# Mixture phase: part of the combine-weight blocks loaded as plain rows and transposed on the tensor engine through the hidden-transpose PSUM bank

A Trainium2 kernel in raw Bass, reviewed for correctness before it was run.

## The reference

~~~python
import numpy as np
import jax
import jax.numpy as jnp
def _softmax(x, axis=-1):
    return jax.nn.softmax(x, axis=axis)
def _gelu(x):
    return jax.nn.gelu(x, approximate=True)
def _silu(x):
    return jax.nn.silu(x)
def _sigmoid(x):
    return jax.nn.sigmoid(x)
def _layernorm(x, axis=-1, eps=1e-05):
    m = jnp.mean(x, axis=axis, keepdims=True)
    v = jnp.var(x, axis=axis, keepdims=True)
    return (x - m) / jnp.sqrt(v + eps)
def _scatter_add(tgt, idx, src, axis=0):
    return tgt.at[idx].add(src)
def _segment_sum(src, seg, n):
    return jax.ops.segment_sum(src, seg, n)
kernel_name = 'mk_gnn_ffn_d1_gnn_r8_961ee9'
def setup_inputs(seed: int=0):
    np.random.seed(seed)
    _w = jnp.asarray
    def _rec_inputs():
        import jax
        import jax.numpy as jnp
        _gk = jax.random.key(seed)
        x = -0.0001126 + 1 * jax.random.normal(jax.random.fold_in(_gk, 1), (6250, 768), jnp.float32)
        src = jax.random.randint(jax.random.fold_in(_gk, 2), (100000,), 0, 6250, jnp.int32)
        dst = jnp.minimum((6250 * jax.random.uniform(jax.random.fold_in(_gk, 3), (100000,)) ** 2.0).astype(jnp.int32), 49999)
        _o = jnp.argsort(dst, stable=True)
        src = src[_o]
        dst = dst[_o]
        return (x, src, dst)
    x, src, dst = _rec_inputs()
    def _L0_gnn_setup():
        import jax, jax.numpy as jnp
        import numpy as np
        N_NODES = 1250
        D = 768
        N_EDGES = 20000
        def gcn_conv(x, W, b, src, dst, n_nodes):
            h = x @ W
            deg = jax.ops.segment_sum(jnp.ones_like(dst, dtype=h.dtype), dst, num_segments=n_nodes)
            dinv = jnp.where(deg > 0, jax.lax.rsqrt(deg), 0.0)
            norm = dinv[src] * dinv[dst]
            msgs = h[src] * norm[:, None]
            out = jax.ops.segment_sum(msgs, dst, num_segments=n_nodes)
            return out + b
        def add_self_loops(edge_index, n_nodes):
            loop = jnp.arange(n_nodes, dtype=edge_index.dtype)
            src = jnp.concatenate([edge_index[0], loop])
            dst = jnp.concatenate([edge_index[1], loop])
            return (src, dst)
        key = jax.random.key(seed)
        k1, k2, k3, k4 = jax.random.split(key, 4)
        x = jax.random.normal(k1, (N_NODES, D), dtype=jnp.float32)
        edge_index = jax.random.randint(k2, (2, N_EDGES), 0, N_NODES, dtype=jnp.int32)
        glorot = float(np.sqrt(6.0 / (D + D)))
        W1 = jax.random.uniform(k3, (D, D), jnp.float32, -glorot, glorot)
        W2 = jax.random.uniform(k4, (D, D), jnp.float32, -glorot, glorot)
        b1 = jnp.zeros((D,), jnp.float32)
        b2 = jnp.zeros((D,), jnp.float32)
        return {'x': x, 'W1': W1, 'b1': b1, 'W2': W2, 'b2': b2, 'edge_index': edge_index}
    _L0_gnn_all = _L0_gnn_setup()
    _L0_gnn_in = {k: v for k, v in _L0_gnn_all.items() if k in ('W1', 'b1', 'W2', 'b2')}
    del _L0_gnn_all
    def _L0_ffn_setup():
        import jax, jax.numpy as jnp
        import numpy as np
        B, L, D = (4, 1024, 768)
        E, S, H = (32, 32, 384)
        EPS = 1e-12
        def _l2norm(v, axis):
            n = jnp.sqrt(jnp.sum(v * v, axis=axis, keepdims=True))
            return v / jnp.maximum(n, EPS)
        key = jax.random.key(seed)
        ks = jax.random.split(key, 6)
        x = jax.random.normal(ks[0], (B, L, D), dtype=jnp.float32)
        phi = jax.random.normal(ks[1], (D, E, S), dtype=jnp.float32) / np.sqrt(D)
        scale = jnp.ones((1,), dtype=jnp.float32)
        w1 = jax.random.normal(ks[2], (E, D, H), dtype=jnp.float32) / np.sqrt(D)
        b1 = jax.random.normal(ks[3], (E, H), dtype=jnp.float32) * 0.01
        w2 = jax.random.normal(ks[4], (E, H, D), dtype=jnp.float32) / np.sqrt(H)
        b2 = jax.random.normal(ks[5], (E, D), dtype=jnp.float32) * 0.01
        return {'x': x, 'phi': phi, 'scale': scale, 'w1': w1, 'b1': b1, 'w2': w2, 'b2': b2}
    _L0_ffn_all = _L0_ffn_setup()
    _L0_ffn_in = {k: v for k, v in _L0_ffn_all.items() if k in ('phi', 'scale', 'w1', 'b1', 'w2', 'b2')}
    del _L0_ffn_all
    return {'x': x, 'src': src, 'dst': dst, 'L0_gnn_W1': _L0_gnn_in['W1'], 'L0_gnn_b1': _L0_gnn_in['b1'], 'L0_gnn_W2': _L0_gnn_in['W2'], 'L0_gnn_b2': _L0_gnn_in['b2'], 'L0_ffn_phi': _L0_ffn_in['phi'], 'L0_ffn_scale': _L0_ffn_in['scale'], 'L0_ffn_w1': _L0_ffn_in['w1'], 'L0_ffn_b1': _L0_ffn_in['b1'], 'L0_ffn_w2': _L0_ffn_in['w2'], 'L0_ffn_b2': _L0_ffn_in['b2']}
def reference(x, src, dst, L0_gnn_W1, L0_gnn_b1, L0_gnn_W2, L0_gnn_b2, L0_ffn_phi, L0_ffn_scale, L0_ffn_w1, L0_ffn_b1, L0_ffn_w2, L0_ffn_b2):
    import jax
    import jax.numpy as jnp
    def _L0_gnn_ref(x, W1, b1, W2, b2, edge_index):
        import jax, jax.numpy as jnp
        import numpy as np
        N_NODES = 1250
        D = 768
        N_EDGES = 20000
        def gcn_conv(x, W, b, src, dst, n_nodes):
            h = x @ W
            deg = jax.ops.segment_sum(jnp.ones_like(dst, dtype=h.dtype), dst, num_segments=n_nodes)
            dinv = jnp.where(deg > 0, jax.lax.rsqrt(deg), 0.0)
            norm = dinv[src] * dinv[dst]
            msgs = h[src] * norm[:, None]
            out = jax.ops.segment_sum(msgs, dst, num_segments=n_nodes)
            return out + b
        def add_self_loops(edge_index, n_nodes):
            loop = jnp.arange(n_nodes, dtype=edge_index.dtype)
            src = jnp.concatenate([edge_index[0], loop])
            dst = jnp.concatenate([edge_index[1], loop])
            return (src, dst)
        n = x.shape[0]
        src, dst = add_self_loops(edge_index, n)
        h = gcn_conv(x, W1, b1, src, dst, n)
        h = jax.nn.relu(h)
        out = gcn_conv(h, W2, b2, src, dst, n)
        return out
    def _L0_ffn_ref(x, phi, scale, w1, b1, w2, b2):
        import jax, jax.numpy as jnp
        import numpy as np
        B, L, D = (4, 1024, 768)
        E, S, H = (32, 32, 384)
        EPS = 1e-12
        def _l2norm(v, axis):
            n = jnp.sqrt(jnp.sum(v * v, axis=axis, keepdims=True))
            return v / jnp.maximum(n, EPS)
        b, l, d = x.shape
        xn = _l2norm(x, axis=2)
        phin = scale * _l2norm(phi, axis=0)
        logits = jnp.einsum('bld,des->bles', xn, phin)
        d_w = jax.nn.softmax(logits, axis=-1)
        c_w = jax.nn.softmax(logits.reshape(b, l, E * S), axis=-1)
        slots = jnp.einsum('bld,bles->besd', xn, d_w)
        h = jax.nn.gelu(jnp.einsum('besd,edh->besh', slots, w1) + b1[:, None, :], approximate=False)
        eo = jnp.einsum('besh,ehd->besd', h, w2) + b2[:, None, :]
        eo = eo.reshape(b, E * S, d)
        return jnp.einsum('bkd,blk->bld', eo, c_w)
    edge_index = jnp.stack([src, dst])
    x = x + _L0_gnn_ref(_layernorm(x, axis=-1), L0_gnn_W1, L0_gnn_b1, L0_gnn_W2, L0_gnn_b2, edge_index)
    x = x + _L0_ffn_ref(_layernorm(x, axis=-1)[None], L0_ffn_phi, L0_ffn_scale, L0_ffn_w1, L0_ffn_b1, L0_ffn_w2, L0_ffn_b2)[0]
    return x
_drawn_inputs = setup_inputs
def setup_inputs(seed=0):
    import zlib
    import numpy as np
    out = dict(_drawn_inputs(seed))
    spreads = {'L0_gnn_b1': (0.0, 0.1), 'L0_gnn_b2': (0.0, 0.1)}
    factors = {'L0_ffn_phi': 64.0, 'L0_ffn_b1': 48.344, 'L0_ffn_b2': 32.079}
    for name, (base, spread) in spreads.items():
        noise = np.random.default_rng([zlib.crc32(name.encode()), seed]).standard_normal(out[name].shape)
        drawn = base * np.exp(spread * noise) if base else spread * noise
        out[name] = jnp.asarray(drawn.astype(out[name].dtype))
    for name, factor in factors.items():
        out[name] = (out[name] * factor).astype(out[name].dtype)
    return out
~~~

## The kernel before

This version passed the check below.

Parts that the change does not touch are left out, as marked.

~~~python
from contextlib import ExitStack
import concourse.bass as bass
from concourse import mybir
F32 = mybir.dt.float32
F16 = mybir.dt.float16
I32 = mybir.dt.int32
ALU = mybir.AluOpType
ACT = mybir.ActivationFunctionType
AX_X = mybir.AxisListType.X
P = 128
N = 6250
D = 768
E = 100000
DC = D // P
NBR = (N + P - 1) // P
NB = 50
TAIL = N - (NBR - 1) * P
ET = (E + P - 1) // P
EF = E // P
QC = 7
CT = 17
CW = 18
NT = NBR * CT
ACCS = 4
ZERO_ACC = 2
SPARE_ACC = 3
NOWHERE = 200
FAR = 4096.0
HT = 16
NX = 32
NS = 32
K = NX * NS
H = 384
HC = H // P
KC = K // P
GB = 3
G = P // NS
EPS_LN = 1e-5
EPS_L2 = 1e-12
XS = 2.0 ** 10
AS = 2.0 ** -8
US = 2.0 ** 10
PS = 2.0 ** 14
TOP = 2.0 ** 14
# ... lines 45 to 74 left out
def gnn_ffn(nc, x, src, dst, W1, b1, W2, b2, phi, scale, w1, eb1, w2, eb2, out):
    src_pad = nc.dram_tensor("src_pad", (QC * P, P), I32).ap()
    dst_pad = nc.dram_tensor("dst_pad", (QC * P, P), I32).ap()
    tab_dram = nc.dram_tensor("tab_dram", (QC * P, 4), I32).ap()
    table1 = nc.dram_tensor("table1", (NBR * P, 2 * D), F16).ap()
    table2 = nc.dram_tensor("table2", (NBR * P, 2 * D), F16).ap()
    x_pad = nc.dram_tensor("x_pad", (NBR * P, D), F32).ap()
    x2_dram = nc.dram_tensor("x2_dram", (NBR * P, D), F32).ap()
    part_dram = nc.dram_tensor("part_dram", (NBR * P, D), F32).ap()
    cw_dram = nc.dram_tensor("cw_dram", (NBR * P, 2 * K), F16).ap()
    with ExitStack() as top:
        def sb(name, shape, dt):
            return top.enter_context(nc.sbuf_tensor(name, shape, dt))
# ... lines 88 to 105 left out
        w_in = [nc.alloc_semaphore(f"w_in{q}") for q in range(2)]
# ... lines 107 to 109 left out
        w1_in = [nc.alloc_semaphore(f"w1_in{q}") for q in range(2 * G)]
        w2_in = [nc.alloc_semaphore(f"w2_in{q}") for q in range(G)]
# ... lines 112 to 114 left out
        with ExitStack() as mid:
            phi_h = phi_mem[:, 0:DC * K].rearrange("p (c k) -> p c k", c=DC)
            phi_l = phi_mem[:, DC * K:2 * DC * K].rearrange("p (c k) -> p c k", c=DC)
            brow2 = mid.enter_context(nc.sbuf_tensor("brow2", [P, D], F32))
            scl = mid.enter_context(nc.sbuf_tensor("scl", [P, 1], F32))
            with ExitStack() as conv:
                def sbc(name, shape, dt):
                    return conv.enter_context(nc.sbuf_tensor(name, shape, dt))
# ... lines 123 to 128 left out
            xn_mem = mid.enter_context(nc.sbuf_tensor("xn_mem", [P, (XN - 2) * 2 * D], F16))
            dw_mem = mid.enter_context(nc.sbuf_tensor("dw_mem", [P, DW * 2 * K], F16))
# ... lines 131 to 135 left out
def prepare(nc, x, src, dst, src_pad, dst_pad, tab_dram, x_pad, acc, dloc, idx, tab, dinv, dinv_as,
            lnf, lnb, valid, ident16, iota_x, table1, W1, W2, w_in):
    with ExitStack() as ctx:
        sems = phase_semaphores(nc, ctx)
        def sem(name):
            sems.append(nc.alloc_semaphore(name))
            return sems[-1]
        def sb(name, shape, dt):
            return ctx.enter_context(nc.sbuf_tensor(name, shape, dt))
        def ps(name, shape, dt):
            return ctx.enter_context(nc.psum_tensor(name, shape, dt))
        TR = 6
        WB = DC * K // D
        XCH = 7
        AHEAD = 32
# ... lines 151 to 623 left out
def first_layer(nc, table, table2, w_in, b1, b2, phi, scale, Ws, brow, brow2, inv, out2, idx, dloc, tab, dinv, dinv_as, dinv_s2,
                dinv_g, phi_h, phi_l, scl, phi_f, phi_mem, ident16, iota_x, rows_mem, sums_mem, misc_mem):
    with ExitStack() as ctx:
        sems = phase_semaphores(nc, ctx)
        def sem(name):
            sems.append(nc.alloc_semaphore("a_" + name))
            return sems[-1]
        def sb(name, shape, dt):
            return ctx.enter_context(nc.sbuf_tensor("a_" + name, shape, dt))
# ... lines 633 to 646 left out
        SQ_AT = 4
        NORM_AT = SQ_AT + DC + 2
        RECIP_AT = NORM_AT + 1
        NR = 4
        UNIT_AT = RECIP_AT + NR
        HIGH_AT = UNIT_AT + DC
# ... lines 653 to 676 left out
        part = ctx.enter_context(nc.psum_tensor("a_part", [P, 2 * 1024], F32))
        ps_t = ctx.enter_context(nc.psum_tensor("a_ps_t", [P, 2, 1024], F16))
        ps_o = ctx.enter_context(nc.psum_tensor("a_ps_o", [P, 1024], F32))
# ... lines 680 to 696 left out
        with nc.Block() as block:
# ... lines 698 to 727 left out
            def _(act):
                def wipe():
                    for at in (0, 1024):
                        nc.scalar.activation(part[:, at:at + D], zeros[:, :].to_broadcast([P, D]), ACT.Copy).then_inc(wiped, 1)
                def phi_parts(i):
                    c = i - SQ_AT
                    if 0 <= c < DC:
# ... lines 735 to 737 left out
                        wait(act, sqp_sum, c - 2)
                        nc.scalar.activation(norm if c == 0 else sq[c % 2], phi_f[:, c, :], ACT.Square).then_inc(sqp_r, 1)
                    c = i - HIGH_AT
                    if 0 <= c < DC:
                        act.wait_ge(unit, DC)
                        nc.scalar.activation(phi_h[:, c, :], phi_f[:, c, :], ACT.Copy, scale=US).then_inc(hip, 1)
                act.wait_ge(cleared, 1)
                wipe()
# ... lines 746 to 751 left out
                nc.scalar.activation(sqw, Wf2, ACT.Square).then_inc(sq2_r, 1)
                act.wait_ge(scaled, 1)
                nc.scalar.activation(flat(W1s[0]), Wf1, ACT.Copy, scale=sc1[:, 0:1]).then_inc(hi1, 1)
                for i in range(NBR + 1):
                    if i < NBR:
                        b = own_block(act, tab, i)
                        a = own_sum(act, tab, i)
                        act.wait_ge(based, 2 * i + 1)
                        nc.scalar.activation(acc_rows(a), zeros[:, :].to_broadcast([P, D]), ACT.Copy).then_inc(zeroed, 1)
                        act.wait_ge(evicted, i + 1)
                        wipe()
                        act.wait_ge(owned, i + 1)
                        wait(act, v_turned, i)
                        nc.scalar.activation(v2[:, 0, :], tmp[:, :], ACT.Copy, scale=dinv_as[:, bass.ds(b, 1)]).then_inc(v_hi, 1)
                        if i == 0:
                            act.wait_ge(col_part, 1)
                            nc.scalar.activation(flat(W2s[0]), Wf2, ACT.Copy, scale=sc2[:, 0:1]).then_inc(hi2, 1)
                            act.wait_ge(bound_r, 1)
                            nc.scalar.activation(top2[:, :], top2[:, :], ACT.Sqrt).then_inc(bound_s, 1)
                    j = i - 1
                    if j >= 0:
# ... lines 773 to 775 left out
                        wait(act, stored[j % 2], 16 * (j // 2))
                        nc.scalar.activation(stage[:, j % 2, 0:D], ps_o[:, 0:D], ACT.Copy, scale=out2[:, 0:1]).then_inc(t_hi, 1)
                    if i == NORM_AT - 1:
                        act.wait_ge(normed, 1)
                        nc.scalar.activation(norm, ps_s[:, 0:K], ACT.Sqrt).then_inc(rooted, 1)
                    if i < NBR:
                        act.wait_ge(v_turned, i + 1)
                        wait(act, prod2, i)
                        nc.scalar.activation(vT[:, 0, :], ps_t[:, 0, 0:D], ACT.Copy).then_inc(vt_hi, 1)
                        phi_parts(i)
                        act.wait_ge(biased, i + 1)
# ... lines 787 to 789 left out
                        act.wait_ge(prod1, i + 1)
                        nc.scalar.activation(vT[:, 0, :], ps_t[:, 0, 0:D], ACT.Copy).then_inc(ht_hi, 1)
            @block.vector
            def _(v):
# ... lines 794 to 797 left out
                def weight_maxima():
                    v.wait_ge(w1_in, 16 * DC)
                    v.tensor_reduce(mx[:, 0:1], Wf1, AX_X, ALU.max, apply_absolute_value=True).then_inc(maxed, 1)
                    v.wait_ge(w2_in, 16 * DC)
                    v.tensor_reduce(mx[:, 1:2], Wf2, AX_X, ALU.max, apply_absolute_value=True).then_inc(maxed, 1)
                def weight_scales():
                    v.wait_ge(b_in, 16)
# ... lines 805 to 812 left out
                    power_scale(nc, v, link, wm[:, 1:2], pw[:, :], sc2[:, :], out2[:, :], TOP)
                    v.nop().then_inc(scaled, 1)
                    link(v.tensor_scalar(inv[:, :], inv[:, :], 1.0 / (XS * AS), None, ALU.mult))
                    power_scale(nc, v, link, bm[:, :], pw[:, :], sh[:, :], invh[:, :], TOP)
# ... lines 817 to 866 left out
                v.memset(ones32[:, :], 1.0).then_inc(ones, 1)
                v.tensor_copy(ident32[:, :], ident16[:, :]).then_inc(ones, 1)
                weight_maxima()
                v.memset(acc[:, :, :], 0.0).then_inc(cleared, 1)
# ... lines 871 to 931 left out
            def _(pe):
# ... lines 933 to 944 left out
                for i in range(NBR + 2):
# ... lines 946 to 977 left out
                    if i == 1:
                        pe.wait_ge(ones, 2)
                        pe.wait_ge(f1_r, 1)
                        nc.tensor.matmul(ps_s[:, 0:1], ones32[:, :], f1[:, :], start=True, stop=True).then_inc(f1_sum, 1)
                        pe.wait_ge(col_part, 1)
                        for a, z in ((0, 512), (512, D)):
# ... lines 984 to 993 left out
                    if i == 0:
                        pe.wait_ge(top_r, 1)
                        nc.tensor.matmul(ps_o[:, 512:514], ones32[0:2, :], top_d[:, :], start=True, stop=True).then_inc(allmax, 1)
                    if 0 <= i - 1 < NBR:
                        pe.wait_ge(vt_hi, i)
# ... lines 999 to 1009 left out
XN = 8
DW = 6
ROWS_RING = 14
LATE_BINS = range(NBR - 4, NBR)
# ... lines 1014 to 1019 left out
def second_layer(nc, table, idx, dloc, tab, dinv_g, brow, valid, phi_h, phi_l, scl, slots, ident16, iota_x, x_pad, x2_dram, cw_dram,
                 rows_mem, sums_mem, misc_mem, w1, w2, w1_first, w1_second, w2_place, w1_in, w2_in, xn_mem, dw_mem):
    with ExitStack() as ctx:
        sems = phase_semaphores(nc, ctx)
        def sem(name):
            sems.append(nc.alloc_semaphore("m_" + name))
            return sems[-1]
        def sb(name, shape, dt):
            return ctx.enter_context(nc.sbuf_tensor("m_" + name, shape, dt))
        RING = ROWS_RING
        UNITS = 2 * DC
        PER = UNITS // GB
        LAG = 5
# ... lines 1033 to 1055 left out
        Z = sb("Z", [P, 1], F32)
        rZ = sb("rZ", [P, 1], F32)
        part = ctx.enter_context(nc.psum_tensor("m_part", [P, 3 * 512], F32))
        ps_t = ctx.enter_context(nc.psum_tensor("m_ps_t", [P, 1024], F16))
        ps_l = ctx.enter_context(nc.psum_tensor("m_ps_l", [P, K], F32))
        ps_s = ctx.enter_context(nc.psum_tensor("m_ps_s", [P, 2, 512], F32))
# ... lines 1062 to 1072 left out
        OWN = ((0, 0, 512), (1024, 512, D))
        DON = ((512, 0, 512), (1280, 512, D))
# ... lines 1075 to 1100 left out
        with nc.Block() as block:
            @block.sync
            def _(sp):
                for i in range(NBR + 3):
# ... lines 1105 to 1136 left out
                    if 0 <= k < NBR:
                        b3 = own_block(sp, tab, k)
                        sp.wait_ge(cw_hi, k + 1)
                        sp.wait_ge(cw_lo, k + 1)
                        sp.dma_start(cw_dram[bass.ds(b3 * P, P), :], cst[:, :]).then_inc(cw_out, 16)
                sp.wait_ge(cw_out, 16 * NBR)
                sp.wait_ge(dw_lo, NBR)
# ... lines 1144 to 1153 left out
            def _(act):
                def wipe():
                    nc.scalar.activation(part[:, :], zeros[:, :].to_broadcast([P, 3 * 512]), ACT.Copy).then_inc(wiped, 1)
                act.wait_ge(cleared, 2)
                wipe()
                for i in range(1, NBR + 2):
                    j, k = i - 1, i - 2
                    if 0 <= j < NBR:
                        a = own_sum(act, tab, j)
                        act.wait_ge(based, 2 * j + 1)
                        nc.scalar.activation(acc_rows(a), zeros[:, :].to_broadcast([P, D]), ACT.Copy).then_inc(zeroed, 1)
                        act.wait_ge(evicted, 2 * j + 2)
                        wipe()
                        act.wait_ge(var_r, j + 1)
                        nc.scalar.activation(sv[:, :], sv[:, :], ACT.Sqrt).then_inc(rooted, 1)
                    if 0 <= k < NBR:
                        act.wait_ge(logits, k + 1)
                        wait(act, cw_lo, k)
                        nc.scalar.activation(lg[:, :], ps_l[:, :], ACT.Copy, scale=scl[:, 0:1]).then_inc(lg_r, 1)
                    if 0 <= j < NBR:
                        act.wait_ge(coef, j + 1)
# ... lines 1175 to 1180 left out
                    if 0 <= j < NBR:
                        act.wait_ge(hi_turned, j + 1)
                        wait(act, logits, j)
                        nc.scalar.activation(xT[:, 0, :], ps_t[:, 0:D], ACT.Copy).then_inc(xt_hi, 1)
                    if 0 <= k < NBR:
                        act.wait_ge(maxed, k + 1)
                        nc.scalar.activation(lg[:, :], lg[:, :], ACT.Exp, bias=nM[:, 0:1], accum_out=Z[:, 0:1]).then_inc(cexp, 1)
                    if 0 <= k < NBR:
                        act.wait_ge(dwf_r, k + 1)
                        wait(act, unit_r, dw_free(k))
                        nc.scalar.activation(dw[:, k % DW, 0, :], dwf[:, :], ACT.Copy).then_inc(dw_hi, 1)
                        act.wait_ge(rz_r, k + 1)
                        wait(act, cw_out, 16 * k)
                        nc.scalar.activation(cst[:, 0:K], lg[:, :], ACT.Copy, scale=rZ[:, 0:1]).then_inc(cw_hi, 1)
            @block.vector
            def _(v):
# ... lines 1197 to 1200 left out
                def add(i, n):
# ... lines 1202 to 1209 left out
                    else:
                        v.wait_ge(added, tile - (UNITS if g <= whole else DC) + 1)
                        v.tensor_tensor(slots[:, c, a:a + 512], slots[:, c, a:a + 512], ps_s[:, tile % 2, :], ALU.add).then_inc(added, 1)
                v.memset(zeros[:, :], 0.0).then_inc(cleared, 1)
# ... lines 1214 to 1227 left out
                for i in range(1, last):
                    j, k = i - 1, i - 2
                    if 0 <= j < NBR:
# ... lines 1231 to 1236 left out
                        for at, f, e in OWN:
                            v.tensor_tensor(tmp[:, f:e], part[:, at:at + e - f], base[:, f:e], ALU.add).then_inc(scaled_u, 1)
                        v.wait_ge(zeroed, j + 1)
                        for at, f, e in DON:
                            v.tensor_tensor(theirs[:, f:e], theirs[:, f:e], part[:, at:at + e - f], ALU.add).then_inc(evicted, 1)
                        v.wait_ge(scaled_u, 3 * j + 2)
                        v.scalar_tensor_tensor(tmp[:, :], tmp[:, :], dinv_g[:, bass.ds(b, 1)], brow[:, :], ALU.mult, ALU.add).then_inc(scaled_u, 1)
# ... lines 1244 to 1272 left out
                    if 0 <= k < NBR:
                        v.wait_ge(lg_r, k + 1)
                        link(v.tensor_reduce(m[:, :], by_expert(lg[:, :]), AX_X, ALU.max))
                        v.tensor_reduce(nM[:, :], m[:, :], AX_X, ALU.max, negate=True).then_inc(maxed, 1)
                        wait(v, dw_lo, k)
                        v.tensor_tensor(by_expert(dwf[:, :]), by_expert(lg[:, :]), m[:, :].unsqueeze(2).to_broadcast([P, NX, NS]),
# ... lines 1279 to 1371 left out
def mixture(nc, w1, eb1, w2, eb2, slots, cw_dram, part_dram, x2_dram, ident16, out, rows_mem, w1_first, w1_second, w2s, w1_head, w2_head, iota_x, idx,
            xn_mem, dw_mem, brow2):
    with ExitStack() as ctx:
        sems = phase_semaphores(nc, ctx)
        def sem(name):
            sems.append(nc.alloc_semaphore("e_" + name))
            return sems[-1]
        def sb(name, shape, dt):
            return ctx.enter_context(nc.sbuf_tensor("e_" + name, shape, dt))
        NG = NX // G
        HG = NG // 2
        HK = KC // 2
        RT = 4 + DC
        AHEAD = RT - 2
        RO = 4
        RX = 4
        EARLY = 31
        late = list(range(EARLY, NBR))
        order, n_late = [], 0
        for b in range(EARLY):
            order.append(b)
            if (b + 1) * (len(late) - 2) // EARLY > n_late:
                order.append(late[n_late])
                n_late += 1
        order += late[n_late:]
        place = {b: o for o, b in enumerate(order)}
        units = [(b, 0) for b in range(EARLY)] + [(b, h) for b in order for h in range(2) if b >= EARLY or h == 1]
        NU = len(units)
        STEP = 7
        up_at = {2 + STEP * g: HG + g for g in range(HG)}
        turn_at = {k + 1: g for k, g in up_at.items()}
        down_at = {k + 2: g for k, g in up_at.items()}
        MAX_AT = max(down_at) + 1
        SCALE_AT = MAX_AT + 1
        HIGH_AT = SCALE_AT + 1
        LOW_AT = HIGH_AT + 1
        assert LOW_AT < EARLY
        w1s = (w1_first, w1_second)
        bias1, bias2 = pieces(iota_x[:, :, :].rearrange("p n t -> p (n t)").bitcast(F32), (H, D))
        hb, hT = pieces(idx[:, :].bitcast(F32), (H, H))
        parts = list(pieces(rows_mem[:, 2 * G * DC * H:].bitcast(F32), (D,) * RO))
        rows = list(pieces(w1s[1].rearrange("p g c h -> p (g c h)"), (D,) * (3 * RX)))
        xb, pb, ob = rows[0:RX], rows[RX:2 * RX], rows[2 * RX:3 * RX]
        ident32 = sb("ident32", [P, P], F32)
        ones = sb("ones", [1, P], F32)
        _, xn = row_places(xn_mem, rows_mem)
        dw = dw_mem[:, :].rearrange("p (q h k) -> p q h k", q=DW, h=2)
        spare, free = [b % XN for b in LATE_BINS if b % XN < XN - 2], 1
        assert all(q < free or q >= free + HK for q in spare)
        eo = xn_mem[:, free * 2 * D:(free + HK) * 2 * D].bitcast(F32).rearrange("p (c d) -> p c d", c=HK)
# ... lines 1422 to 1424 left out
        am = sb("am", [P, 2], F32)
        top1 = sb("top1", [1, 2], F32)
        pw = sb("pw", [P, 1], F32)
        sc = sb("sc", [P, 2], F32)
        inv = sb("inv", [P, 2], F32)
        cT0 = sb("cT", [P, KC, P], F16)
        cT = [cT0[:, :, :], brow2[:, 0:KC * P // 2].bitcast(F16).rearrange("p (k n) -> p k n", k=KC)]
        cT += [xn_mem[:, q * 2 * D:q * 2 * D + KC * P].rearrange("p (k n) -> p k n", k=KC) for q in spare]
        assert len(cT) == 4
        cT += [slots[:, c, 0:K // 2].bitcast(F16).rearrange("p (k n) -> p k n", k=KC) for c in range(DC)]
        ps_h = ctx.enter_context(nc.psum_tensor("e_ph", [P, 512], F32))
        ps_g = ctx.enter_context(nc.psum_tensor("e_pg", [P, 512], F32))
        ps_e = ctx.enter_context(nc.psum_tensor("e_pe", [P, 1024], F32))
        ps_o = ctx.enter_context(nc.psum_tensor("e_po", [P, 2, 1024], F32))
        w1_in = (w1_head, [sem(f"w1_in{q}") for q in range(2 * G)])
        w2_in = (w2_head, [sem(f"w2_in{q}") for q in range(G)])
        b1_in = [sem(f"b1_in{half}") for half in range(2)]
        b2_in = [sem(f"b2_in{half}") for half in range(2)]
        cw_in = [sem(f"cw_in{q}") for q in range(RT)]
        x_in = [sem(f"x_in{q}") for q in range(RX)]
        p_in = [sem(f"p_in{q}") for q in range(RX)]
        part_out = [sem(f"part_out{q}") for q in range(RO)]
        stored = [sem(f"stored{q}") for q in range(RX)]
        (ident_r, ones_r, up, hb_r, act_r, turned, back, down, eo_r, mx_r, maxed, across, topped, spread_out, scaled, e_hi, e_lo, prod,
         act_done, summed, dve_done, late_sum, late_added, dve) = (sem(n) for n in (
             "ident_r", "ones_r", "up", "hb_r", "act_r", "turned", "back", "down", "eo_r", "mx_r", "maxed", "across", "topped", "spread_out", "scaled",
             "e_hi", "e_lo", "prod", "act_done", "summed", "dve_done", "late_sum", "late_added", "dve"))
        w1_v = w1.rearrange("e (p c) h -> p e c h", p=P)
        w2_v = w2.rearrange("e (p c) d -> p e c d", p=P)
        late_units = {0: (0, 1, 2), 1: (3, 4), 2: (5,)}
        def dve_count(k):
            return k - EARLY + 1
        def last_use(o):
            return dve_count(units.index((order[o], 1)))
        def free_product(eng, k):
            if 0 <= k < EARLY:
                eng.wait_ge(act_done, k + 1)
            elif k >= EARLY:
                eng.wait_ge(dve_done, dve_count(k))
        def writes_ob(k):
            b, h = units[k]
# ... lines 1466 to 1471 left out
        def load_bias1(eng, g):
            wait(eng, hb_r, g)
            for q in range(G):
                eng.dma_start(bias1[NS * q:NS * (q + 1), :], eb1[g * G + q:g * G + q + 1, :].to_broadcast([NS, H])).then_inc(b1_in[g // HG], 16)
        def load_bias2(eng, g):
            wait(eng, eo_r, g)
            for q in range(G):
                eng.dma_start(bias2[NS * q:NS * (q + 1), :], eb2[g * G + q:g * G + q + 1, :].to_broadcast([NS, D])).then_inc(b2_in[g // HG], 16)
        def load_up(eng, g, qs):
            wait(eng, up, g - 1)
            for q in qs:
                eng.dma_start(w1s[g % 2][:, q], w1_v[:, g * G + q:g * G + q + 1, :, :].rearrange("p o c h -> p (o c) h")).then_inc(w1_in[g // HG][G * (g % 2) + q], 16)
        def load_down(eng, g, qs):
            wait(eng, down, g)
            for q in qs:
                eng.dma_start(w2s[:, q], w2_v[:, g * G + q:g * G + q + 1, :, :].rearrange("p o c h -> p (o c) h")).then_inc(w2_in[g // HG][q], 16)
        up_from = {0: HG + 1, 9: HG + 2, 16: HG + 3}
        down_from = {5: HG + 1, 12: HG + 2, 19: HG + 3}
        with nc.Block() as block:
            @block.sync
            def _(sp):
                def turned_weights(k):
                    b, h = units[k]
                    wait(sp, prod, k - RT + 1)
                    if 2 <= k < 4:
                        sp.wait_ge(late_sum, DC)
                    if 4 <= k < RT:
                        sp.wait_ge(up, HG)
                    for half in range(2):
                        at = half * K + h * HK * P
                        sp.dma_start(cT[k % RT][:, half * HK:(half + 1) * HK, :], cw_dram[b * P:(b + 1) * P, at:at + HK * P],
                                     transpose=True).then_inc(cw_in[k % RT], 16)
                def block_rows(k):
                    b, h = units[k]
                    o = place[b]
                    if (b < EARLY) == (h == 1):
                        sp.wait_ge(up, NG)
                        if o >= RX:
                            sp.wait_ge(dve_done, last_use(o - RX))
                        sp.dma_start(xb[o % RX], x2_dram[b * P:(b + 1) * P, :]).then_inc(x_in[o % RX], 16)
                    if b < EARLY and h == 1:
                        sp.wait_ge(part_out[b % RO], 16 * (b // RO + 1))
                        sp.dma_start(pb[o % RX], part_dram[b * P:(b + 1) * P, :]).then_inc(p_in[o % RX], 16)
                load_up(sp, 2, range(G))
# ... lines 1516 to 1545 left out
            def _(act):
# ... lines 1547 to 1549 left out
                def hidden(g):
                    act.wait_ge(turned, g + 1)
                    wait(act, down, g)
                    nc.scalar.activation(hT[:, :], ps_g[:, 0:H], ACT.Copy).then_inc(back, 1)
                def high(half):
                    act.wait_ge(scaled, half + 1)
                    act.wait_ge(late_sum, DC)
                    for c in range(HK):
                        nc.scalar.activation(eh[:, HK * half + c, :], eo[:, c, :], ACT.Copy, scale=sc[:, half:half + 1]).then_inc(e_hi, 1)
                for g in range(HG):
                    gelu(g)
                    hidden(g)
                high(0)
                for k in range(NU):
                    b, h = units[k]
                    if k in up_at:
                        gelu(up_at[k])
                    if k in turn_at:
                        hidden(turn_at[k])
                    if k == HIGH_AT:
                        high(1)
                    if k < EARLY:
                        act.wait_ge(prod, k + 1)
                        wait(act, part_out[k % RO], 16 * (k // RO))
                        nc.scalar.activation(parts[k % RO], ps_o[:, k % 2, 0:D], ACT.Copy, scale=inv[:, 0:1]).then_inc(act_done, 1)
                        act.wait_ge(act_done, k + 1)
                        act.dma_start(part_dram[b * P:(b + 1) * P, :], parts[k % RO]).then_inc(part_out[k % RO], 16)
                    elif k in ob_of:
                        o = ob_of[k]
                        act.wait_ge(dve_done, dve_count(k))
                        rows = TAIL if b == NBR - 1 else P
                        act.dma_start(out[b * P:b * P + rows, :], ob[o % RX][0:rows]).then_inc(stored[o % RX], 16)
                for q in range(RO):
                    act.wait_ge(part_out[q], 16 * len(range(q, EARLY, RO)))
                for q in range(RX):
                    act.wait_ge(stored[q], 16 * len(range(q, n_ob, RX)))
            @block.vector
            def _(v):
                link = Chain(v, dve)
                v.memset(ones[:, :], 1.0).then_inc(ones_r, 1)
                v.tensor_copy(ident32[:, :], ident16[:, :]).then_inc(ident_r, 1)
                def hidden_bias(g):
                    v.wait_ge(up, g + 1)
                    v.wait_ge(b1_in[g // HG], 16 * G * (g % HG + 1))
                    wait(v, turned, g)
                    v.scalar_tensor_tensor(hb[:, :], ps_h[:, 0:H], 1.0 / (US * PS), bias1[:, :], ALU.mult, ALU.add).then_inc(hb_r, 1)
                def expert_out(g):
                    v.wait_ge(down, g + 1)
                    v.wait_ge(b2_in[g // HG], 16 * G * (g % HG + 1))
                    if g >= HG:
                        v.wait_ge(e_lo, HK)
                    v.tensor_tensor(eo[:, g % HK, :], ps_e[:, 0:D], bias2[:, :], ALU.add).then_inc(eo_r, 1)
                    v.wait_ge(eo_r, g + 1)
                    v.tensor_reduce(mx4[:, g % HK:g % HK + 1], eo[:, g % HK, :], AX_X, ALU.max, apply_absolute_value=True).then_inc(mx_r, 1)
                def largest(half):
                    v.wait_ge(mx_r, HG * (half + 1))
                    v.tensor_reduce(mx[:, half:half + 1], mx4[:, :], AX_X, ALU.max).then_inc(maxed, 1)
                def top(half):
                    v.wait_ge(across, half + 1)
                    v.tensor_reduce(top1[:, half:half + 1], ps_g[0:1, H:H + P], AX_X, ALU.max).then_inc(topped, 1)
                def scale(half):
                    v.wait_ge(spread_out, half + 1)
                    link(v.tensor_copy(am[:, half:half + 1], ps_g[:, H:H + 1]))
                    power_scale(nc, v, link, am[:, half:half + 1], pw[:, :], sc[:, half:half + 1], inv[:, half:half + 1], TOP)
                    v.tensor_scalar(inv[:, half:half + 1], inv[:, half:half + 1], 1.0 / PS, None, ALU.mult).then_inc(scaled, 1)
                def low(half):
                    for c in range(HK):
                        v.wait_ge(e_hi, HK * half + c + 1)
                        v.scalar_tensor_tensor(el[:, HK * half + c, :], eo[:, c, :], sc[:, half:half + 1], eh[:, HK * half + c, :],
                                               ALU.mult, ALU.subtract).then_inc(e_lo, 1)
                def late_add(c):
                    v.wait_ge(late_sum, c + 1)
                    v.tensor_tensor(slots[:, c, K // 2:K], slots[:, c, K // 2:K], ps_o[:, c % 2, 0:K // 2], ALU.add).then_inc(late_added, 1)
                hidden_bias(0)
                for g in range(HG):
# ... lines 1625 to 1636 left out
                for k in range(NU):
# ... lines 1638 to 1653 left out
                    if b < EARLY:
                        v.wait_ge(p_in[p % RX], 16 * (1 + sum(1 for e in order[:p] if e < EARLY and place[e] % RX == p % RX)))
                        v.tensor_tensor(xb[p % RX], xb[p % RX], pb[p % RX], ALU.add).then_inc(summed, 1)
                        v.wait_ge(summed, b + 1)
                    v.wait_ge(prod, k + 1)
                    if k in ob_of:
                        o = ob_of[k]
                        wait(v, dve_done, dve_count(k) - 1)
                        v.wait_ge(up, NG)
                        wait(v, stored[o % RX], 16 * (o // RX))
                        v.scalar_tensor_tensor(ob[o % RX], ps_o[:, k % 2, 0:D], inv[:, h:h + 1], xb[p % RX], ALU.mult, ALU.add).then_inc(dve_done, 1)
                    else:
                        v.scalar_tensor_tensor(xb[p % RX], ps_o[:, k % 2, 0:D], inv[:, h:h + 1], xb[p % RX], ALU.mult, ALU.add).then_inc(dve_done, 1)
            @block.tensor
            def _(pe):
                def up_product(g):
                    wait(pe, hb_r, g)
                    if g == HG:
                        pe.wait_ge(late_added, DC)
                    for q in range(G):
                        pe.wait_ge(w1_in[g // HG][G * (g % 2) + q], 16 * (g % HG // 2 + 1))
                    for c in range(DC):
                        for q in range(G):
                            mm = nc.tensor.matmul(ps_h[NS * q:NS * (q + 1), 0:H], slots[:, c, g * P + NS * q:g * P + NS * (q + 1)], w1s[g % 2][:, q, c, :],
                                                  start=(c == 0), stop=(c == DC - 1))
                    mm.then_inc(up, 1)
                def turn(g):
                    pe.wait_ge(ident_r, 1)
                    pe.wait_ge(act_r, g + 1)
                    wait(pe, back, g)
                    for c in range(HC):
                        mm = nc.tensor.transpose(ps_g[:, c * P:(c + 1) * P], spread(hb[:, :], HC)[:, c, :], ident32[:, :])
                    mm.then_inc(turned, 1)
                def down_product(g):
                    pe.wait_ge(back, g + 1)
                    wait(pe, eo_r, g)
                    for q in range(G):
                        pe.wait_ge(w2_in[g // HG][q], 16 * (g % HG + 1))
                    for c in range(HC):
                        for a, e in ((0, 512), (512, D)):
                            for q in range(G):
                                mm = nc.tensor.matmul(ps_e[NS * q:NS * (q + 1), a:e], hT[:, c * P + NS * q:c * P + NS * (q + 1)], w2s[:, q, c, a:e],
                                                      start=(c == 0), stop=(c == HC - 1))
                    mm.then_inc(down, 1)
                def product(k):
                    h = units[k][1]
                    pe.wait_ge(cw_in[k % RT], 32 * (k // RT + 1))
                    free_product(pe, k - 2)
                    if k == 0:
                        pe.wait_ge(late_added, DC)
                    for c in range(HK):
                        pe.wait_ge(e_hi, HK * h + c + 1)
                        pe.wait_ge(e_lo, HK * h + c + 1)
                        for half, ee in ((0, eh), (0, el), (1, eh)):
                            for a, e in ((0, 512), (512, D)):
                                mm = nc.tensor.matmul(ps_o[:, k % 2, a:e], cT[k % RT][:, half * HK + c, :], ee[:, HK * h + c, a:e],
                                                      start=(c == 0 and half == 0 and ee is eh), stop=(c == HK - 1 and half == 1))
                    mm.then_inc(prod, 1)
                def across_partitions(half):
                    pe.wait_ge(maxed, half + 1)
                    pe.wait_ge(back, HG * (half + 1))
                    nc.tensor.transpose(ps_g[0:1, H:H + P], mx[:, half:half + 1], ident32[:, :]).then_inc(across, 1)
                def to_partitions(half):
                    pe.wait_ge(ones_r, 1)
                    pe.wait_ge(topped, half + 1)
                    nc.tensor.matmul(ps_g[:, H:H + 1], ones[:, :], top1[:, half:half + 1], start=True, stop=True).then_inc(spread_out, 1)
                def late_unit(c):
                    wait(pe, late_added, c - 1)
                    for b in LATE_BINS:
                        for xh, dh in ((0, 0), (0, 1), (1, 0)):
                            mm = nc.tensor.matmul(ps_o[:, c % 2, 0:K // 2], spread(xn[b % XN][:, xh, :], DC)[:, c, :], dw[:, b % DW, dh, K // 2:K],
                                                  start=(b == LATE_BINS[0] and xh == 0 and dh == 0), stop=(b == LATE_BINS[-1] and xh == 1))
                    mm.then_inc(late_sum, 1)
                up_product(0)
                for g in range(HG):
# ... lines 1729 to 1738 left out
                to_partitions(0)
                for k in range(NU):
                    if k == MAX_AT + 1:
                        across_partitions(1)
                    if k == MAX_AT + 2:
                        to_partitions(1)
                    if k in up_at:
                        up_product(up_at[k])
                    if k in turn_at:
                        turn(turn_at[k])
                    if k in down_at:
                        down_product(down_at[k])
                    product(k)
_INS = ["x", "src", "dst", "L0_gnn_W1", "L0_gnn_b1", "L0_gnn_W2", "L0_gnn_b2", "L0_ffn_phi", "L0_ffn_scale",
        "L0_ffn_w1", "L0_ffn_b1", "L0_ffn_w2", "L0_ffn_b2"]
def kernel(**inputs):
    import numpy as _np
    import concourse.bacc as _bacc
    from concourse import mybir as _mybir
    from concourse.bass_utils import run_bass_kernel_spmd as _run
    nc = _bacc.Bacc("TRN2", target_bir_lowering=False, num_devices=1)
    arrays, args = {}, []
    for name in _INS:
        a = _np.ascontiguousarray(inputs[name])
        arrays[f"in_{name}_dram"] = a
        args.append(nc.dram_tensor(f"in_{name}_dram", a.shape, _mybir.dt.from_np(a.dtype), kind="ExternalInput").ap())
    out = nc.dram_tensor("out_0_dram", (N, D), F32, kind="ExternalOutput").ap()
# ... lines 1766 to 1769 left out
~~~

## The change

The last phase loads every block of combine weights with a DMA transpose. This change loads twelve of the early units as plain row copies instead, turns them with eight tensor-engine transposes into an fp16 view of `ps_g`, and has the scalar engine copy the result back over the same `cT` slot. The turn for unit k+1 is issued one trip ahead, just before `product(k)`, so it overlaps the products. Two new semaphores, `cw_turned` and `cw_copied`, order the turn, the copy and the product, and share `ps_g` with the hidden transposes and the maximum broadcast.

~~~diff
--- before.py
+++ after.py
@@ -1398,15 +1398,21 @@
         units = [(b, 0) for b in range(EARLY)] + [(b, h) for b in order for h in range(2) if b >= EARLY or h == 1]
         NU = len(units)
         STEP = 7
         up_at = {2 + STEP * g: HG + g for g in range(HG)}
+        up_of = {g: k for k, g in up_at.items()}
         turn_at = {k + 1: g for k, g in up_at.items()}
         down_at = {k + 2: g for k, g in up_at.items()}
         MAX_AT = max(down_at) + 1
         SCALE_AT = MAX_AT + 1
         HIGH_AT = SCALE_AT + 1
         LOW_AT = HIGH_AT + 1
         assert LOW_AT < EARLY
+        by_rows = [k for k in range(5, MAX_AT) if k - 1 not in turn_at and k % 7 in (0, 2, 3, 5)]
+        def rows_before(k):
+            return sum(q < k for q in by_rows)
+        def turns_before(k):
+            return HG + sum(q <= k for q in turn_at)
         w1s = (w1_first, w1_second)
         bias1, bias2 = pieces(iota_x[:, :, :].rearrange("p n t -> p (n t)").bitcast(F32), (H, D))
         hb, hT = pieces(idx[:, :].bitcast(F32), (H, H))
         parts = list(pieces(rows_mem[:, 2 * G * DC * H:].bitcast(F32), (D,) * RO))
@@ -1433,8 +1439,9 @@
         assert len(cT) == 4
         cT += [slots[:, c, 0:K // 2].bitcast(F16).rearrange("p (k n) -> p k n", k=KC) for c in range(DC)]
         ps_h = ctx.enter_context(nc.psum_tensor("e_ph", [P, 512], F32))
         ps_g = ctx.enter_context(nc.psum_tensor("e_pg", [P, 512], F32))
+        ps_c = ps_g[:, :].bitcast(F16)
         ps_e = ctx.enter_context(nc.psum_tensor("e_pe", [P, 1024], F32))
         ps_o = ctx.enter_context(nc.psum_tensor("e_po", [P, 2, 1024], F32))
         w1_in = (w1_head, [sem(f"w1_in{q}") for q in range(2 * G)])
         w2_in = (w2_head, [sem(f"w2_in{q}") for q in range(G)])
@@ -1445,11 +1452,11 @@
         p_in = [sem(f"p_in{q}") for q in range(RX)]
         part_out = [sem(f"part_out{q}") for q in range(RO)]
         stored = [sem(f"stored{q}") for q in range(RX)]
         (ident_r, ones_r, up, hb_r, act_r, turned, back, down, eo_r, mx_r, maxed, across, topped, spread_out, scaled, e_hi, e_lo, prod,
-         act_done, summed, dve_done, late_sum, late_added, dve) = (sem(n) for n in (
+         act_done, summed, dve_done, late_sum, late_added, cw_turned, cw_copied, dve) = (sem(n) for n in (
              "ident_r", "ones_r", "up", "hb_r", "act_r", "turned", "back", "down", "eo_r", "mx_r", "maxed", "across", "topped", "spread_out", "scaled",
-             "e_hi", "e_lo", "prod", "act_done", "summed", "dve_done", "late_sum", "late_added", "dve"))
+             "e_hi", "e_lo", "prod", "act_done", "summed", "dve_done", "late_sum", "late_added", "cw_turned", "cw_copied", "dve"))
         w1_v = w1.rearrange("e (p c) h -> p e c h", p=P)
         w2_v = w2.rearrange("e (p c) d -> p e c d", p=P)
         late_units = {0: (0, 1, 2), 1: (3, 4), 2: (5,)}
         def dve_count(k):
@@ -1498,10 +1505,14 @@
                     if 4 <= k < RT:
                         sp.wait_ge(up, HG)
                     for half in range(2):
                         at = half * K + h * HK * P
-                        sp.dma_start(cT[k % RT][:, half * HK:(half + 1) * HK, :], cw_dram[b * P:(b + 1) * P, at:at + HK * P],
-                                     transpose=True).then_inc(cw_in[k % RT], 16)
+                        if k in by_rows:
+                            sp.dma_start(cT[k % RT][:, half * HK:(half + 1) * HK, :],
+                                         cw_dram[b * P:(b + 1) * P, at:at + HK * P].rearrange("t (c n) -> t c n", n=P)).then_inc(cw_in[k % RT], 16)
+                        else:
+                            sp.dma_start(cT[k % RT][:, half * HK:(half + 1) * HK, :], cw_dram[b * P:(b + 1) * P, at:at + HK * P],
+                                         transpose=True).then_inc(cw_in[k % RT], 16)
                 def block_rows(k):
                     b, h = units[k]
                     o = place[b]
                     if (b < EARLY) == (h == 1):
@@ -1565,8 +1576,11 @@
                     if k in up_at:
                         gelu(up_at[k])
                     if k in turn_at:
                         hidden(turn_at[k])
+                    if k + 1 in by_rows:
+                        act.wait_ge(cw_turned, rows_before(k + 1) + 1)
+                        nc.scalar.activation(cT[(k + 1) % RT].rearrange("p k n -> p (k n)"), ps_c, ACT.Copy).then_inc(cw_copied, 1)
                     if k == HIGH_AT:
                         high(1)
                     if k < EARLY:
                         act.wait_ge(prod, k + 1)
@@ -1680,8 +1694,10 @@
                 def turn(g):
                     pe.wait_ge(ident_r, 1)
                     pe.wait_ge(act_r, g + 1)
                     wait(pe, back, g)
+                    if g >= HG:
+                        wait(pe, cw_copied, rows_before(up_of[g] + 1))
                     for c in range(HC):
                         mm = nc.tensor.transpose(ps_g[:, c * P:(c + 1) * P], spread(hb[:, :], HC)[:, c, :], ident32[:, :])
                     mm.then_inc(turned, 1)
                 def down_product(g):
@@ -1697,8 +1713,10 @@
                     mm.then_inc(down, 1)
                 def product(k):
                     h = units[k][1]
                     pe.wait_ge(cw_in[k % RT], 32 * (k // RT + 1))
+                    if k in by_rows:
+                        pe.wait_ge(cw_copied, rows_before(k) + 1)
                     free_product(pe, k - 2)
                     if k == 0:
                         pe.wait_ge(late_added, DC)
                     for c in range(HK):
@@ -1708,10 +1726,20 @@
                             for a, e in ((0, 512), (512, D)):
                                 mm = nc.tensor.matmul(ps_o[:, k % 2, a:e], cT[k % RT][:, half * HK + c, :], ee[:, HK * h + c, a:e],
                                                       start=(c == 0 and half == 0 and ee is eh), stop=(c == HK - 1 and half == 1))
                     mm.then_inc(prod, 1)
+                def turn_weights(k):
+                    pe.wait_ge(cw_in[k % RT], 32 * (k // RT + 1))
+                    pe.wait_ge(back, turns_before(k - 1))
+                    pe.wait_ge(scaled, 1)
+                    wait(pe, cw_copied, rows_before(k))
+                    for c in range(KC):
+                        mm = nc.tensor.transpose(ps_c[:, c * P:(c + 1) * P], cT[k % RT][:, c, :], ident16[:, :])
+                    mm.then_inc(cw_turned, 1)
                 def across_partitions(half):
                     pe.wait_ge(maxed, half + 1)
+                    if half == 1:
+                        pe.wait_ge(cw_copied, len(by_rows))
                     pe.wait_ge(back, HG * (half + 1))
                     nc.tensor.transpose(ps_g[0:1, H:H + P], mx[:, half:half + 1], ident32[:, :]).then_inc(across, 1)
                 def to_partitions(half):
                     pe.wait_ge(ones_r, 1)
@@ -1747,8 +1775,10 @@
                     if k in turn_at:
                         turn(turn_at[k])
                     if k in down_at:
                         down_product(down_at[k])
+                    if k + 1 in by_rows:
+                        turn_weights(k + 1)
                     product(k)
 _INS = ["x", "src", "dst", "L0_gnn_W1", "L0_gnn_b1", "L0_gnn_W2", "L0_gnn_b2", "L0_ffn_phi", "L0_ffn_scale",
         "L0_ffn_w1", "L0_ffn_b1", "L0_ffn_w2", "L0_ffn_b2"]
 def kernel(**inputs):
~~~

## The check

The check is the build for the chip, then a run in the instruction-level simulator with its race detector on. The run must end, and the outputs must be finite and agree with the reference within bounds. The ways it can end:

A. it passes
B. a data race: two accesses to the same memory (SBUF, PSUM or DRAM) that nothing orders, a PSUM bank conflict among them
C. a semaphore race: a wait that different increments can meet, or an increment or clear that is not ordered with a wait and can change what the wait sees
D. deadlock or hang: instructions wait on each other for ever, whether the build finds the cycle, the simulator stops, or the run times out
E. NaN or inf turns up in an output or on the way
F. wrong values: finite, but they differ from the reference by more than the check allows
G. a read of memory that was never written or still holds another tile's data, or an access out of bounds
H. the build refuses the kernel: no space, an operand or instruction that the hardware rules do not allow, or a check of the builder such as low-precision accumulation
I. the chip stops the program with an error

## The review, before the run

**Sets, worked out.** `up_at` is {2:4, 9:5, 16:6, 23:7}. `turn_at` has keys 3, 10, 17, 24 and `MAX_AT` is 26. `by_rows` is [5, 7, 9, 10, 12, 14, 16, 17, 19, 21, 23, 24], twelve units, all below `EARLY`, so h is 0. Each `turn_weights(q)` is issued in PE trip q-1, and the matching ACT copy sits in ACT trip q-1.

**Layout and dtype.** Rows land as `cT[t, c, n]`. Each 128x128 transpose gives `[n, c, t]`, the layout that the DMA transpose produces. `ps_c` is 1024 fp16 columns, exactly one 2 KiB bank. The transposes are fp16 in and out with `ident16`, and the copy back is fp16. Safe.

**`cT` slots.** PE waits for 32 × (k//RT+1) on `cw_in` before the transposes. ACT overwrites the slot only after `cw_turned`. `product(k)` waits for `rows_before(k) + 1` copies. The next load of the slot waits on `prod`, which covers all of this transitively. Units 5, 7 and 9 use the lower halves of `slots`, guarded as before by `sp.wait_ge(up, HG)`. Safe.

**`turn_weights` writing `ps_g`.**
- Earlier hidden transposes are covered by `pe.wait_ge(back, turns_before(k - 1))`.
- The half-0 broadcast read is covered by `pe.wait_ge(scaled, 1)`.
- The previous row copy is covered by `wait(pe, cw_copied, rows_before(k))`.

These are complete. `across_partitions(1)` waits for all twelve copies. Safe.

**`turn(g)` writing `ps_g[:, 0:384]` after a row turn.** This is the place to distrust. The guard is `wait(pe, cw_copied, rows_before(up_of[g] + 1))`.
- For g = 5, `up_of` is 9, so it waits for `rows_before(10)`, which counts 5, 7 and 9: three copies.
- Before the turn in trip 10, PE has already issued `turn_weights(10)` in trip 9, so four turns have gone through `ps_c`. The copy of unit 10 is not covered.
- For g = 6 it waits for 7 of 8 copies, missing unit 17.
- For g = 7 it waits for 11 of 12, missing unit 24.
- For g = 4 both counts are 0.

The filter `k - 1 not in turn_at` keeps a row turn out of a turn's own trip. It does not keep one out of the trip before.

Other edges that might order the two:
- `act_r >= 6` comes from `gelu(5)`, which precedes the row copy in ACT trip 9, so it says nothing of that copy.
- `back >= 5` comes from `hidden(4)` in ACT trip 3.
- `product(9)`, which lies between, waits for `rows_before(9) + 1`, again three copies, and for `act_done >= 8`, which ACT reaches in trip 7.
- `product(10)` does wait for the fourth copy, but PE issues it after `turn(5)`.

So ACT's read of `ps_c` for unit 10 and PE's write of the same bytes of `ps_g` are unordered. The 24 matmuls of `product(9)` probably give the copy time to finish, so values may well come out right. Time is not an ordering, though, and a happens-before detector should report it. The PSUM page of the Trainium skill also says that a TensorE write meeting a ScalarE read in one bank and quadrant raises a collision error.

**Deadlock.** ACT's copy in trip k needs PE's turn in trip k. That turn needs copies of units up to k, made in ACT trips up to k-1, and `back` from earlier trips. No cycle.

**Semaphores.** Only ACT increments `cw_copied` and only PE increments `cw_turned`, one per row unit, twelve each. No wait is ambiguous.

**Numerics.** The identity transposes and same-dtype copies change no value beyond the existing fp16 split.

The guard in `turn` needs `rows_before(up_of[g] + 2)`.

Chances: A 8, B 84, C 2, D 2, E 1, F 1, G 0.5, H 1, I 0.5.

Forecast: B

## The result

The version failed with a data race.

~~~text
PsumBankConflict: PSUM bank conflict (core 0): PE WRITE(e_pg) and the earlier Activation READ(e_pg) both use PSUM bank 1, partitions 0-31, and nothing orders them: the earlier instruction is Activation instruction #1182 and engine PE is only synchronized with Activation instructions through #1181. Two engines may not access one 2048-byte PSUM bank within the same 32-partition quadrant at the same time, reads included and whether or not their bytes overlap (here partitions 0-127 on Activation and 0-127 on PE): the bank is one single-ported RAM per partition and the hardware does not arbitrate. On trn2 the NEFF runs to completion and NRT reports TRAINIUM_NC_ERROR_TYPE_PSUM_COLLISION (NRT_EXEC_COMPLETED_WITH_ERR, code 1004), a colliding read can return corrupted data and a colliding Activation or DVE write is mostly dropped; measured for every pairing of a PE write, an Activation read or write and a DVE read or write in one block, clean across quadrants and across banks. Order the two with a semaphore wait, or put them on different banks. (neuron-cc's scheduler fences such pairs, in a pass concourse does not run; Tile serializes the accesses to each PSUM bank.)
Prior Instruction I-74581 : ACT Activation wait:S[e_cw_turned]>=4 out=[dt.float16@e_cT_set:[[1024, 128], [1, 1024]]] in=[dt.float16@e_pg_set:[[1024, 128], [1, 1024]], 0, 1, 0] func=ActivationFunctionType.Copy  update:S[e_cw_copied]++1
Current Instruction I-76241 :  PE Matmult wait:S[e_cw_copied]>=3 out=[dt.float32@e_pg_set:[[512, 128], [1, 128]]] in=[dt.float32@e_ident32_set:[[128, 128], [1, 128]], dt.float32@idx_set:[[833, 128], [3, 128]]] start_tensor_calc=True stop_tensor_calc=True is_transpose=True tile_size=(128, 128) tile_position=(0, 0) 
~~~

## The repair

A later version passed the same check. Against the failing version:

~~~diff
--- before.py
+++ after.py
@@ -1690,19 +1690,19 @@
                         for q in range(G):
                             mm = nc.tensor.matmul(ps_h[NS * q:NS * (q + 1), 0:H], slots[:, c, g * P + NS * q:g * P + NS * (q + 1)], w1s[g % 2][:, q, c, :],
                                                   start=(c == 0), stop=(c == DC - 1))
                     mm.then_inc(up, 1)
                 def turn(g):
                     pe.wait_ge(ident_r, 1)
                     pe.wait_ge(act_r, g + 1)
                     wait(pe, back, g)
                     if g >= HG:
-                        wait(pe, cw_copied, rows_before(up_of[g] + 1))
+                        wait(pe, cw_copied, rows_before(up_of[g] + 2))
                     for c in range(HC):
                         mm = nc.tensor.transpose(ps_g[:, c * P:(c + 1) * P], spread(hb[:, :], HC)[:, c, :], ident32[:, :])
                     mm.then_inc(turned, 1)
                 def down_product(g):
                     pe.wait_ge(back, g + 1)
                     wait(pe, eo_r, g)
                     for q in range(G):
                         pe.wait_ge(w2_in[g // HG][q], 16 * (g % HG + 1))
                     for c in range(HC):
~~~

## Why

**The fault.** `ps_c` is an fp16 view of the whole of `ps_g`, one 2048-byte bank. Row turns for the combine weights and the hidden turns therefore write overlapping bytes. ACT must finish reading one before PE starts the next. In `turn` that order is meant to come from

`wait(pe, cw_copied, rows_before(up_of[g] + 1))`

`rows_before(n)` counts the members of `by_rows` below n. From the code, `by_rows` is 5, 7, 9, 10, 12, 14, 16, 17, 19, 21, 23, 24. The row turn of unit q is issued one trip early, in trip q-1, by `if k + 1 in by_rows: turn_weights(k + 1)`. The hidden turn of group g runs in trip `up_of[g] + 1`. Every row turn issued in an earlier trip belongs to a unit q with q-1 <= `up_of[g]`, that is q < `up_of[g] + 2`. The guard stops one short of that.

For g = 5, `up_of[5]` is 9 and the hidden turn is in trip 10.
- PE trip 9 issues `turn_weights(10)`, the fourth row turn, and then `product(9)`.
- ACT trip 9 issues the copy for unit 10. It waits for `rows_before(10) + 1` = 4 turns and reads all of `ps_c`.
- PE trip 10 calls `turn(5)`, which waits for `rows_before(10)` = 3 copies and writes `ps_g[:, 0:384]`.

The tool's message shows this pair. The earlier Activation waits for `S[e_cw_turned]>=4`, reads `e_pg` as fp16 and writes `e_cT`. The Matmult has `is_transpose=True`, takes `idx` (the home of `hb`), writes `e_pg`, and waits for `S[e_cw_copied]>=3`. PE is synchronized with Activation through #1181, one instruction before the copy at #1182.

No other visible line between the two closes the gap. `product(9)` waits for three copies, and for `act_done` from ACT trip 7. `product(10)` waits for the fourth copy, but comes after `turn(5)` in PE order. `turn(5)` also waits for `act_r`. The body of `gelu` is left out, so which instruction is #1181 is not shown; that it is the last of `gelu(5)` is an inference.

The same arithmetic leaves g = 6 at 7 of 8 copies and g = 7 at 11 of 12. For g = 4 nothing is missing. The run stopped at the first pair, so those two sites were not reported.

**The repair.** One line changes: `rows_before(up_of[g] + 2)`. The counts become 4, 8 and 12, which is every row turn PE has issued before that hidden turn. PE then writes the bank only after ACT has finished reading it. This orders the two accesses, so it cures the fault rather than hiding it. The repaired version passed the same check.

The new wait adds no cycle. Unit 10's turn comes in PE trip 9, before the waiter. ACT's copy comes in ACT trip 9, ahead of that trip's wait for `prod`, and itself waits for that turn alone; `turn(5)` already waited, through `act_r`, for the `gelu(5)` ahead of it.

The other lines of the change are untouched by the repair: the row loads, the copy, the guards in `turn_weights` and `across_partitions`, and the wait in `product`. In particular `turn_weights` waits for `rows_before(k)`, which is right because it asks for the copies of all earlier units.

**Not settled.** No run shows what values the failing version would have produced.

## On a chip

It can do harm: the Trainium skill's PSUM page says a TensorE write meeting a ScalarE read in one bank and quadrant raises `PSUM_COLLISION`, ends the run with status 1004, and mostly gives the reader wrong data. Here the bytes also overlap, so a late copy could put hidden-layer values into the combine weights. Whether they meet in time is not shown: the 24 matmuls of `product(9)` lie between them and may often let the copy finish first.

## The review in hindsight

The review found the cause, the site and the letter. The deciding step was to compare, for each g, the number of row turns PE had already issued with the number of copies `turn` waits for: "it waits for `rows_before(10)`, which counts 5, 7 and 9: three copies", against four turns issued. It then looked for other edges (`act_r`, `back`, `product(9)`, `product(10)`) and found none before calling the pair unordered. The tool's `>=4` and `>=3` are those two numbers, and the repair is the expression it named.

Two remarks left something out, though neither bears on the forecast. It said the filter `k - 1 not in turn_at` keeps a row turn out of a hidden turn's own trip. With these numbers the filter removes nothing, because 4, 11, 18 and 25 all have remainder 4 modulo 7 and the remainder test already drops them. It also named only units 5, 7 and 9 as using the lower halves of `slots`; with `RT` = 10, units 14, 16, 17, 19 and 24 land there too. Their reloads are held by the wait on `prod`, so the verdict of safe stands.

## What to carry to other kernels

When work is moved one trip ahead and shares a bank with older work, count for each writer how many producers were already issued ahead of it in program order, and compare that with the count it waits for. Check whether each guard that derives its count from a trip number allows for the lookahead; a guard indexed by the unit itself, as in `product` and `turn_weights` here, needed no shift. A later instruction's wait on the same semaphore does not protect an earlier write, and matmuls in between give no order by the time they take; in PSUM the ordering between two engines must cover every access to the same bank and 32-partition quadrant, reads included, whether or not the bytes overlap.
